# A change to a kernel

A Trainium2 kernel in Tile. Each change is traced through the code before it is run; then its result is given, and at the end why.

## The inputs

From the reference program:

~~~python
kernel_name = 'mk_adaln_d1_jaxref_r4_9a39cb'
~~~

The reference program's inputs, by name, type and shape:

~~~text
L0_attn_x: float32 [2, 1024, 1024]
L0_attn_wq: float32 [1024, 1024]
L0_attn_wk: float32 [1024, 1024]
L0_attn_wv: float32 [1024, 1024]
L0_attn_wo: float32 [1024, 1024]
L0_ffn_W_base: float32 [1024, 1024]
L0_ffn_b_base: float32 [1024]
L0_ffn_W_gate: float32 [8, 1024]
L0_ffn_W_thr: float32 [1024]
L0_ffn_b_thr: float32 [1]
L0_ffn_A_w: float32 [8, 16, 1024]
L0_ffn_B_w: float32 [8, 1024, 16]
L0_c: float32 [2, 1024]
L0_wmod: float32 [1024, 6144]
~~~

## The kernel

This version passes the check below. Parts that the changes do not touch are left out, as marked.

~~~python
import math
from contextlib import ExitStack
import concourse.bass as bass
import concourse.tile as tile
from concourse import mybir
from concourse.masks import make_identity
from concourse._compat import with_exitstack
F32 = mybir.dt.float32
F32R = mybir.dt.float32r
BF16 = mybir.dt.bfloat16
AF = mybir.ActivationFunctionType
ALU = mybir.AluOpType
AX = mybir.AxisListType
PSUM = mybir.MemoryType.PSUM if hasattr(mybir, "MemoryType") else bass.MemoryType.PSUM
DRAM = bass.MemoryType.DRAM
P = 128
D = 1024
NB = 2
S = 1024
KB = 8
NG = 8
CH = 512
SCALE = 1.0 / math.sqrt(32.0)
# ... lines 24 to 30 stand in the diff
    ctx: ExitStack,
    tc: tile.TileContext,
    x: bass.AP,
    wqkv: bass.AP,
    wo: bass.AP,
    wf: bass.AP,
    wfz: bass.AP,
    bw: bass.AP,
    cT: bass.AP,
    wmod: bass.AP,
    bbase: bass.AP,
    bthr: bass.AP,
    ropec: bass.AP,
    ropes: bass.AP,
    out: bass.AP,
):
    nc = tc.nc
    PE, ACT, DVE, POOL = nc.tensor, nc.scalar, nc.vector, nc.gpsimd
    dma = nc.sync.dma_start
    cp = ctx.enter_context(tc.tile_pool(name="cp", bufs=1))
    dr = ctx.enter_context(tc.tile_pool(name="dr", bufs=1, space=DRAM))
    ps = ctx.enter_context(tc.tile_pool(name="ps", bufs=1, space=PSUM))
    ACT.preload_act_table_set("natural_log_exp_and_others")
# ... lines 54 to 111 stand in the diff
            out=maskb[:, S - P :], in_=maskb[:, S - P :], pattern=[[-1, P]],
            compare_op=ALU.is_ge, fill=NEG, base=0, channel_multiplier=1,
        )
        maskt = ap.tile([P, P], BF16, name="maskt")
        POOL.memset(maskt, 0.0)
        POOL.affine_select(
            out=maskt, in_=maskt, pattern=[[1, P]],
            compare_op=ALU.is_ge, fill=NEG, base=0, channel_multiplier=-1,
        )
        rc = ap.tile([P, S], F32, name="rc")
        rs = ap.tile([P, S], F32, name="rs")
        KSt = [
            [ap.tile([98, 4, CH], F32R, name=f"ks_{i}_{c}") for c in range(2)] for i in range(2)
        ]
# ... lines 126 to 220 stand in the diff
                for wi, xi in ((0, 0), (0, 1), (1, 0)):
                    yield
                    PE.matmul(
# ... lines 224 to 245 stand in the diff
                parts = (hi, hi, lo)
            else:
                dst = KSt[n % 2][c]
                parts = (hi, lo, hi)
            for j, s in enumerate(parts):
                for h in range(4):
                    dma(
# ... lines 253 to 258 stand in the diff
            ls = ap.tile([P, 16], F32, name=f"ls_{n}_{c}", tag="ls", bufs=2)
            for i in range(4):
                keys = (4 * c + i + 1) * P
                for h in range(4):
                    yield
                    s1 = ps.tile([P, S], F32, name=f"s1_{n}_{c}_{i}_{h}", tag="s1", bufs=2)
                    for kc in range(c + 1):
                        lim = min(CH, keys - kc * CH)
                        wd = max(lim, 256)
                        PE.matmul(
                            s1[:, kc * CH : kc * CH + wd],
                            q[0:96, h, i * P : (i + 1) * P],
                            KSt[n % 2][kc][0:96, h, 0:wd],
                            start=True, stop=True,
                        )
                    col = h * 4 + i
                    DVE.tensor_tensor_reduce(
                        out=s1[:, 0:keys], in0=s1[:, 0:keys], in1=maskb[:, S - keys :],
# ... lines 277 to 307 stand in the diff
            pv = ps.tile([P, CH], F32, name=f"pv_{n}_{c}", tag="pv")
            nk = 4 * c + 4
            def values(kb, pt, q0):
                for h in range(4):
                    PE.matmul(
                        pv[32 * h : 32 * h + 32, q0:],
                        V[n, kb // 4][:, kb % 4, 32 * h : 32 * h + 32],
# ... lines 315 to 334 stand in the diff
                        KSt[n % 2][kb // 4][:, h, (kb % 4) * P : (kb % 4 + 1) * P],
                        q[:, h, m0:], start=True, stop=True,
                    )
# ... lines 338 to 361 stand in the diff
            return gen
        def step(gen, k):
# ... lines 364 to 406 stand in the diff
        bt = fp.tile([P, 1], F32, name="bt")
        dma(bt, bthr)
        wz_cols = ((0, NF, 0), (NF, NF, 1), (2 * NF, 256, 2))
        st = {}
        def wo_block(t):
            b, tb = t // 8, t % 8
            c, o = tb // 4, (tb % 4) * P
            if tb == 0:
# ... lines 415 to 421 stand in the diff
            for j in range(2):
                y = ps.tile([P, CH], F32, name=f"y_{t}_{j}", tag="s2", bufs=2)
                i = 0
                for kb in range(KB):
                    for wi, xi in ((0, 0), (1, 0), (0, 1)):
                        PE.matmul(
                            y, at[:, xi, kb, :], wo_t[j][:, wi, kb, :],
                            start=(i == 0), stop=(i == 23),
                        )
                        i += 1
                yg = fp.tile([P, CH], F32, name=f"yg_{t}_{j}", tag="yg", bufs=2)
                sl = slice(j * CH, (j + 1) * CH)
                DVE.tensor_tensor(yg, y, st["ga", b][:, sl], ALU.mult)
                POOL.tensor_tensor(xt[:, sl], xt[:, sl], yg, ALU.add)
            st["x1", t] = xt
            xn = fp.tile([P, D], F32, name=f"xn_{t}", tag="ot", bufs=2)
            layernorm(fp, xn, xt, f"f{t}")
# ... lines 439 to 449 stand in the diff
            hT = st["hT", t]
            z = ps.tile([P, CH], F32, name=f"z_{t}", tag="pv")
            xy = ps.tile([P, 2, CH], F32, name=f"xy_{t}", tag="s1", bufs=2)
            accs = [xy[:, 0], xy[:, 1], z]
            def main(acc, wt, width):
                i = 0
                for kb in range(KB):
                    for wi, xi in ((0, 0), (1, 0), (0, 1)):
                        PE.matmul(
                            acc[:, 0:width], hT[:, xi, kb, :], wt[:, wi, kb, :],
                            start=(i == 0), stop=False, skip_group_check=True,
                        )
                        i += 1
            main(z, wz_t, ZC)
            hg = fp.tile([P, 138], F32, name=f"hg_{t}", tag="hg", bufs=2)
            ACT.copy(hg, z[:, 256:ZC])
            sm = fp.tile([P, 8], F32, name=f"sm_{t}", tag="sm", bufs=2)
            gt = fp.tile([P, 8], F32, name=f"gt_{t}", tag="gt", bufs=2)
            lgt = hg[:, 128:136]
            DVE.tensor_reduce(out=sm[:, 0:1], in_=lgt, axis=AX.X, op=ALU.max, negate=True)
            ACT.activation(gt, lgt, AF.Exp, bias=sm[:, 0:1], accum_out=sm[:, 1:2])
            DVE.tensor_tensor(sm[:, 2:3], hg[:, 136:137], bt, ALU.add)
            ACT.activation(sm[:, 3:4], sm[:, 2:3], AF.Exp, scale=-1.0)
            DVE.tensor_scalar(sm[:, 3:4], sm[:, 3:4], 1.0, None, ALU.add)
            DVE.reciprocal(sm[:, 3:4], sm[:, 3:4])
            DVE.tensor_scalar(sm[:, 3:4], sm[:, 3:4], 0.125, None, ALU.mult)
            DVE.reciprocal(sm[:, 1:2], sm[:, 1:2])
            DVE.tensor_scalar(gt, gt, sm[:, 1:2], sm[:, 3:4], ALU.mult, ALU.subtract)
            DVE.tensor_scalar(gt, gt, 0.0, None, ALU.max)
            DVE.tensor_reduce(out=sm[:, 4:5], in_=gt, axis=AX.X, op=ALU.add)
            DVE.tensor_scalar(sm[:, 5:6], sm[:, 4:5], 0.0, None, ALU.is_equal)
            DVE.tensor_tensor(sm[:, 4:5], sm[:, 4:5], sm[:, 5:6], ALU.add)
            DVE.reciprocal(sm[:, 4:5], sm[:, 4:5])
            DVE.tensor_scalar(gt, gt, sm[:, 4:5], 2.0, ALU.mult, ALU.mult)
            hw = fp.tile([P, 8, 16], F32, name=f"hw_{t}", tag="hw", bufs=2)
            DVE.tensor_tensor(
                hw, hg[:, 0:128].rearrange("p (e r) -> p e r", e=8),
                gt.rearrange("p (e o) -> p e o", o=1).broadcast_to([P, 8, 16]), ALU.mult,
            )
            main(accs[0], wf_t[0], NF)
            main(accs[1], wf_t[1], NF)
            st["hw", t] = (hw, accs)
        def moe_block(t):
            b, tb = t // 8, t % 8
            hw, accs = st["hw", t]
            pt = ps.tile([P, P], F32, name=f"hp_{t}", tag="pj")
            PE.transpose(pt, hw.rearrange("p e r -> p (e r)"), ident)
            ht = fp.tile([P, 2, P], F32R, name=f"ht_{t}", tag="ht", bufs=2)
            DVE.tensor_copy(ht[:, 0, :], pt)
            DVE.tensor_tensor(ht[:, 1, :], pt, ht[:, 0, :].bitcast(F32), ALU.subtract)
            ot = fp.tile([P, D], F32, name=f"ot_{t}", tag="ot", bufs=2)
            for off, width, a in wz_cols:
                for i, (wi, xi) in enumerate(((0, 0), (1, 0), (0, 1))):
                    PE.matmul(
                        accs[a][:, 0:width], ht[:, xi, :], bw_h[:, wi, off : off + width],
                        start=False, stop=(i == 2), skip_group_check=True,
                    )
                sl = slice(off, off + width)
                DVE.tensor_tensor(ot[:, sl], accs[a][:, 0:width], bb[:, sl], ALU.add)
                POOL.tensor_tensor(ot[:, sl], ot[:, sl], st["gb", b][:, sl], ALU.mult)
                POOL.tensor_tensor(ot[:, sl], ot[:, sl], st["x1", t][:, sl], ALU.add)
            dma(out[b, tb * P : (tb + 1) * P, :], ot)
        NT = 16
        wo_block(0)
        tr_block(0)
        for t in range(NT):
            if t + 1 < NT:
                wo_block(t + 1)
            ffn_block(t)
            if t + 1 < NT:
                tr_block(t + 1)
            moe_block(t)
def _layout(inp):
    import numpy as np
    f = lambda n: np.asarray(inp["L0_" + n])
    ac = np.ascontiguousarray
    wqkv = np.stack([f("attn_" + n) for n in ("wq", "wk", "wv")])
    wqkv = wqkv.reshape(3, KB, P, NG, P).transpose(0, 3, 2, 1, 4)
    wo = f("attn_wo").reshape(KB, P, 2, CH).transpose(2, 1, 0, 3)
    wbT = f("ffn_W_base").T
    aT = f("ffn_A_w").reshape(P, D).T
    rest = np.concatenate(
        [
            wbT[:, 2 * NF :], aT, f("ffn_W_gate").T, f("ffn_W_thr")[:, None],
            np.zeros((D, 1), np.float32),
# ... lines 535 to 537 left out
    wf = wbT[:, : 2 * NF].reshape(KB, P, 2, NF).transpose(2, 1, 0, 3)
    wfz = rest.reshape(KB, P, ZC).transpose(1, 0, 2)
    bw = f("ffn_B_w").transpose(0, 2, 1).reshape(P, D)
    cT = f("c").reshape(NB, KB, P).transpose(2, 1, 0)
# ... lines 542 to 546 left out
    ropec = np.tile(cos, (4, 1)).astype(np.float32)
    ropes = np.tile(sin, (4, 1)).astype(np.float32)
    arrs = [
        f("attn_x"), wqkv, wo, wf, wfz, bw, cT, f("wmod"),
        np.broadcast_to(f("ffn_b_base"), (P, D)),
        np.broadcast_to(f("ffn_b_thr"), (P, 1)), ropec, ropes,
    ]
    return [ac(a) for a in arrs]
def kernel(**inputs):
# ... lines 556 to 560 left out
    for i, a in enumerate(_layout(inputs)):
        arrays[f"in_{i}_dram"] = a
        args.append(
            nc.dram_tensor(f"in_{i}_dram", a.shape, mybir.dt.from_np(a.dtype), kind="ExternalInput").ap()
        )
    args.append(nc.dram_tensor("out_0_dram", (NB, S, D), F32, kind="ExternalOutput").ap())
# ... lines 567 to 570 left out
~~~

## The check

Each version is built for the chip and then run in the instruction-level simulator with its race detector on. The run must end, and the outputs must be finite and agree with the reference within bounds. A version can fail by a data race, a semaphore race, a deadlock, NaN or inf, wrong values, a read of memory that it has not written, or a refusal by the build. The simulator fills memory that was never written with NaN and refuses most reads of bytes that still belong to an earlier tile. Tile gives a tile its slot at its first write; tiles of one tag take their slots in the order in which the code first writes them, while other ready work may be reordered; a deadlock over slots is found when the kernel is built.

## Change 1, to the kernel above

~~~diff
--- before.py
+++ after.py
@@ -24,7 +24,7 @@
 EPS = 1e-5
 NEG = -1e30
 ZC = 394
-DEL, LT, VT, PVT, FT = 6, 2, 1, 0, 15
+DEL, FO, RT = 7, 3, 3
 NF = 384
 @with_exitstack
 def adaln_block_kernel(
@@ -54,58 +54,131 @@
     ident = cp.tile([P, P], F32, name="ident")
     make_identity(nc, ident)
     modc = cp.tile([P, 4, KB, NB], F32, name="modc")
+    cst = cp.tile([P, KB, 32], F32, name="cst")
     aT_d = dr.tile([NB, 2, P, 2, NG, CH], F32, name="aT_d")
+    xs_d = dr.tile([2, P, 2, KB, CH], F32, name="xs_d")
     g_d = dr.tile([4, D], F32, name="g_d")
-    def split_rows(dst_hi, dst_lo, src, eng_hi, eng_lo):
-        if eng_hi is ACT:
-            ACT.copy(dst_hi, src)
-        else:
-            eng_hi.tensor_copy(dst_hi, src)
-        eng_lo.tensor_tensor(dst_lo, src, dst_hi.bitcast(F32), ALU.subtract)
-    def rstd_of(pool, mv, tag):
-        v = pool.tile([P, 1], F32, name="v_" + tag, tag="st_v", bufs=2)
-        DVE.tensor_scalar(v, mv[:, 1:2], EPS, None, ALU.add)
-        y = pool.tile([P, 1], F32, name="y_" + tag, tag="st_y", bufs=2)
-        ACT.activation(y, v, AF.Ln)
-        ACT.activation(y, y, AF.Exp, scale=-0.5)
-        t = pool.tile([P, 1], F32, name="t_" + tag, tag="st_t", bufs=2)
-        for _ in range(2):
-            DVE.tensor_tensor(t, y, y, ALU.mult)
-            DVE.tensor_tensor(t, t, v, ALU.mult)
-            DVE.tensor_scalar(t, t, -0.5, 1.5, ALU.mult, ALU.add)
-            DVE.tensor_tensor(y, y, t, ALU.mult)
-        return y
-    def layernorm(pool, dst, src, tag):
+    def split(dst_hi, dst_lo, src, lo_eng):
+        DVE.tensor_copy(dst_hi, src)
+        lo_eng.tensor_tensor(dst_lo, src, dst_hi.bitcast(F32), ALU.subtract)
+    def ln_stats(pool, src, tag):
         st = pool.tile([P, 2, 6], F32, name="bst_" + tag, tag="st_b", bufs=2)
         for j in range(2):
             DVE.bn_stats(st[:, j, :], src[:, j * CH : (j + 1) * CH])
-        mv = pool.tile([P, 2], F32, name="mv_" + tag, tag="st_m", bufs=2)
-        DVE.bn_aggr(mv, st)
-        r = rstd_of(pool, mv, tag)
-        DVE.tensor_scalar(dst, src, mv[:, 0:1], r, ALU.subtract, ALU.mult)
-    def ln_transposed(pool, src, sa, ca, b, dst, tag, tags, ftag, fbufs, lo_eng):
-        for j in range(2):
-            pt = ps.tile([P, 4, P], F32, name=f"tr_{tag}_{j}", tag=tags[j % len(tags)])
-            for i in range(4):
-                kb = 4 * j + i
-                PE.transpose(pt[:, i, :], src[:, kb * P : (kb + 1) * P], ident)
-            full = pool.tile([P, 4, P], F32, name=f"fu_{tag}_{j}", tag=ftag, bufs=fbufs)
-            for i in range(4):
-                kb = 4 * j + i
-                if i % 2 == 0:
-                    ACT.activation(
-                        full[:, i, :], pt[:, i, :], AF.Identity,
-                        bias=modc[:, sa, kb, b : b + 1], scale=modc[:, ca, kb, b : b + 1],
-                    )
-                else:
-                    DVE.tensor_scalar(
-                        full[:, i, :], pt[:, i, :],
-                        modc[:, ca, kb, b : b + 1], modc[:, sa, kb, b : b + 1],
-                        ALU.mult, ALU.add,
-                    )
-            split_rows(dst(0, 4 * j), dst(1, 4 * j), full, DVE, lo_eng)
+        mv = pool.tile([P, 4], F32, name="mv_" + tag, tag="st_m", bufs=2)
+        DVE.bn_aggr(mv[:, 0:2], st)
+        DVE.tensor_scalar(mv[:, 1:2], mv[:, 1:2], EPS, None, ALU.add)
+        return mv
+    def ln_root(mv):
+        ACT.activation(mv[:, 2:3], mv[:, 1:2], AF.Ln)
+        ACT.activation(mv[:, 2:3], mv[:, 2:3], AF.Exp, scale=-0.5)
+    def ln_apply(mv, dst, src):
+        y, t = mv[:, 2:3], mv[:, 3:4]
+        DVE.scalar_tensor_tensor(t, y, mv[:, 1:2], y, ALU.mult, ALU.mult)
+        DVE.tensor_scalar(t, t, -0.5, 1.5, ALU.mult, ALU.add)
+        DVE.tensor_tensor(y, y, t, ALU.mult)
+        DVE.tensor_scalar(dst, src, mv[:, 0:1], y, ALU.subtract, ALU.mult)
+    def layernorm(pool, dst, src, tag):
+        mv = ln_stats(pool, src, tag)
+        ln_root(mv)
+        ln_apply(mv, dst, src)
+    def modulate(dst, src, sa, ca, kb, b, eng):
+        if eng is ACT:
+            ACT.activation(
+                dst, src, AF.Identity,
+                bias=modc[:, sa, kb, b : b + 1], scale=modc[:, ca, kb, b : b + 1],
+            )
+        else:
+            eng.tensor_scalar(
+                dst, src, modc[:, ca, kb, b : b + 1], modc[:, sa, kb, b : b + 1],
+                ALU.mult, ALU.add,
+            )
+    def transposes(name, src, j, tag, bufs=1):
+        pt = ps.tile([P, 4, P], F32, name=name, tag=tag, bufs=bufs)
+        for i in range(4):
+            k0 = (4 * j + i) * P
+            PE.transpose(pt[:, i, :], src[:, k0 : k0 + P], ident)
+        return pt
+    def mod_unit(pm, kb, wm):
+        for j in range(4):
+            PE.matmul(
+                pm[32 * j : 32 * j + 32, :], cst[:, kb, :], wm[:, j * CH : (j + 1) * CH],
+                start=(kb == 0), stop=(kb == KB - 1), tile_position=(0, 32 * j),
+            )
+    def mod_columns(mr, half, which, plus, tag, bufs):
+        pt = transposes(f"mt_{which}", mr, 0, tag, bufs)
+        for jj in range(2):
+            j = 2 * half + jj
+            DVE.tensor_scalar(
+                modc[:, which, 4 * jj : 4 * jj + 4, :], pt[:, :, 32 * j : 32 * j + NB],
+                plus, None, ALU.add,
+            )
+    def mod_gates(pool, tag, mr, half, row):
+        a = pool.tile([P, CH], F32, name=f"ga_{row}", tag=tag, bufs=2)
+        s = pool.tile([P, CH], F32, name=f"gs_{row}", tag=tag, bufs=2)
+        DVE.tensor_scalar(s, mr, 0.0, 2.0, ALU.is_ge, ALU.mult)
+        DVE.tensor_scalar(s, s, 1.0, None, ALU.subtract)
+        DVE.tensor_tensor(a, mr, s, ALU.mult)
+        DVE.tensor_scalar(a, a, 0.25, None, ALU.max)
+        DVE.tensor_tensor(a, a, s, ALU.mult)
+        for jj in range(2):
+            j = 2 * half + jj
+            dma(g_d[row : row + NB, jj * CH : (jj + 1) * CH], a[32 * j : 32 * j + NB, :])
+    def wm_load(pool, gr, kb, tag, bufs):
+        wm = pool.tile([P, 2048], F32, name=f"wm_{gr}_{kb}", tag=tag, bufs=bufs)
+        dma(wm, wmod[kb * P : (kb + 1) * P, gr * 2048 : (gr + 1) * 2048])
+        return wm
+    ra = ctx.enter_context(tc.tile_pool(name="ra", bufs=1, side="right"))
+    xT = {}
+    def x_tiles(b, c):
+        xT[b, c] = ra.tile([P, 2, KB, CH], F32R, name=f"xT_{b}_{c}", tag=f"xT{c}")
+    with ExitStack() as pctx:
+        pp = pctx.enter_context(tc.tile_pool(name="pp", bufs=1))
+        c_sb = pp.tile([P, KB, NB], F32, name="c_sb")
+        dma(c_sb, cT)
+        xts = [pp.tile([P, D], F32, name=f"x_0_{tb}", tag="xp", bufs=4) for tb in range(8)]
+        for tb in range(4):
+            dma(xts[tb], x[0, tb * P : (tb + 1) * P, :])
+        wms = [wm_load(pp, 0, kb, "wm", 4) for kb in range(KB)]
+        for tb in range(4, 8):
+            dma(xts[tb], x[0, tb * P : (tb + 1) * P, :])
+        e_sb = pp.tile([P, KB, NB], F32, name="e_sb")
+        ACT.activation(e_sb, c_sb, AF.Exp, scale=-1.0)
+        DVE.tensor_scalar(e_sb, e_sb, 1.0, None, ALU.add)
+        DVE.reciprocal(e_sb, e_sb)
+        DVE.memset(cst, 0.0)
+        DVE.tensor_tensor(cst[:, :, 0:NB], c_sb, e_sb, ALU.mult)
+        xn = [pp.tile([P, KB, CH], F32, name=f"xnT_{c}") for c in range(2)]
+        def normalise(c):
+            for tb in range(4 * c, 4 * c + 4):
+                layernorm(pp, xts[tb], xts[tb], f"0_{tb}")
+                o = (tb % 4) * P
+                for j in range(2):
+                    pt = transposes(f"tr_0_{tb}_{j}", xts[tb], j, "s1", 2)
+                    dst = xn[c][:, 4 * j : 4 * j + 4, o : o + P]
+                    if j == 0:
+                        ACT.copy(dst, pt)
+                    else:
+                        DVE.tensor_copy(dst, pt)
+        def apply_mod(c):
+            x_tiles(0, c)
+            for kb in range(KB):
+                modulate(xn[c][:, kb, :], xn[c][:, kb, :], 0, 1, kb, 0, DVE if kb % 2 else ACT)
+                split(xT[0, c][:, 0, kb, :], xT[0, c][:, 1, kb, :], xn[c][:, kb, :],
+                      POOL if kb % 3 == 2 else DVE)
+        normalise(0)
+        pm = ps.tile([P, CH], F32, name="pm_0", tag="pv")
+        for kb in range(KB):
+            mod_unit(pm, kb, wms[kb])
+        mr = pp.tile([P, CH], F32, name="mr_0")
+        DVE.tensor_copy(mr, pm)
+        mod_columns(mr, 1, 1, 1.0, "s2", 2)
+        mod_columns(mr, 0, 0, 0.0, "s2", 2)
+        apply_mod(0)
+        normalise(1)
+        apply_mod(1)
     with ExitStack() as actx:
-        ap = actx.enter_context(tc.tile_pool(name="ap", bufs=1))
+        ap = actx.enter_context(tc.tile_pool(name="ap", bufs=1, reuse_waits="tile"))
         maskb = ap.tile([P, S], BF16, name="maskb")
         POOL.memset(maskb, 0.0)
         POOL.affine_select(
@@ -126,95 +199,28 @@
         for i in range(2):
             for c in range(2):
                 POOL.memset(KSt[i][c][96:98].bitcast(F32), 1.0)
-        c_sb = ap.tile([P, KB, NB], F32, name="c_sb")
-        dma(c_sb, cT)
-        e_sb = ap.tile([P, KB, NB], F32, name="e_sb")
-        ACT.activation(e_sb, c_sb, AF.Exp, scale=-1.0)
-        DVE.tensor_scalar(e_sb, e_sb, 1.0, None, ALU.add)
-        DVE.reciprocal(e_sb, e_sb)
-        cst = ap.tile([P, KB, 32], F32, name="cst")
-        DVE.memset(cst, 0.0)
-        DVE.tensor_tensor(cst[:, :, 0:NB], c_sb, e_sb, ALU.mult)
-        def mod_group(gr):
-            pm = ps.tile([P, CH], F32, name=f"pm_{gr}", tag="pv")
-            for kb in range(KB):
-                wm = ap.tile([P, 2048], F32, name=f"wm_{gr}_{kb}", tag="pt", bufs=2)
-                dma(wm, wmod[kb * P : (kb + 1) * P, gr * 2048 : (gr + 1) * 2048])
-                for j in range(4):
-                    PE.matmul(
-                        pm[32 * j : 32 * j + 32, :], cst[:, kb, :], wm[:, j * CH : (j + 1) * CH],
-                        start=(kb == 0), stop=(kb == KB - 1), tile_position=(0, 32 * j),
-                    )
-            mr = ap.tile([P, CH], F32, name=f"mr_{gr}", tag="t1", bufs=2)
-            DVE.tensor_copy(mr, pm)
-            def columns(half, which, plus):
-                pt = ps.tile([P, 4, P], F32, name=f"mt_{gr}_{which}", tag="s2", bufs=2)
-                for t in range(4):
-                    PE.transpose(pt[:, t, :], mr[:, t * P : (t + 1) * P], ident)
-                for jj in range(2):
-                    j = 2 * half + jj
-                    DVE.tensor_scalar(
-                        modc[:, which, 4 * jj : 4 * jj + 4, :], pt[:, :, 32 * j : 32 * j + NB],
-                        plus, None, ALU.add,
-                    )
-            def gates(half, row):
-                a = ap.tile([P, CH], F32, name=f"ga_{gr}", tag="t2", bufs=2)
-                s = ap.tile([P, CH], F32, name=f"gs_{gr}", tag="t2", bufs=2)
-                DVE.tensor_scalar(s, mr, 0.0, 2.0, ALU.is_ge, ALU.mult)
-                DVE.tensor_scalar(s, s, 1.0, None, ALU.subtract)
-                DVE.tensor_tensor(a, mr, s, ALU.mult)
-                DVE.tensor_scalar(a, a, 0.25, None, ALU.max)
-                DVE.tensor_tensor(a, a, s, ALU.mult)
-                for jj in range(2):
-                    j = 2 * half + jj
-                    dma(
-                        g_d[row : row + NB, jj * CH : (jj + 1) * CH], a[32 * j : 32 * j + NB, :]
-                    )
-            if gr == 0:
-                columns(0, 0, 0.0)
-                columns(1, 1, 1.0)
-            elif gr == 1:
-                gates(0, 0)
-                columns(1, 2, 0.0)
-            else:
-                columns(0, 3, 1.0)
-                gates(1, 2)
-        xT = {}
-        def load_batch(b):
-            for c in range(2):
-                xT[b, c] = ap.tile([P, 2, KB, CH], F32R, name=f"xT_{b}_{c}", tag=f"xT{c}")
-            for tb in range(8):
-                xt = ap.tile([P, D], F32, name=f"x_{b}_{tb}", tag="wraw", bufs=2)
-                dma(xt, x[b, tb * P : (tb + 1) * P, :])
-                layernorm(ap, xt, xt, f"{b}_{tb}")
-                c, o = tb // 4, (tb % 4) * P
-                ln_transposed(
-                    ap, xt, 0, 1, b,
-                    lambda hl, k0: xT[b, c][:, hl, k0 : k0 + 4, o : o + P],
-                    f"{b}_{tb}", ["pj", "pj"], "t1", 2, POOL,
-                )
-        def load_w(n, w):
-            g = n % NG
-            raw = ap.tile([P, KB, P], F32, name=f"wr_{n}_{w}", tag="wraw", bufs=2)
-            dma(raw, wqkv[w, g])
-            wt = ap.tile([P, 2, KB, P], F32R, name=f"w_{n}_{w}", tag="w", bufs=3)
-            split_rows(wt[:, 0], wt[:, 1], raw, ACT, POOL)
-            return wt
-        QS, V, W = {}, {}, {}
-        later = []
-        def v_transpose(n, c, vt):
-            pt = ps.tile([P, 4, P], F32, name=f"vp_{n}_{c}", tag="s2", bufs=2)
-            for t in range(4):
-                PE.transpose(pt[:, t, :], vt[:, t * P : (t + 1) * P], ident)
-            V[n, c] = ap.tile([P, 4, P], F32, name=f"v_{n}_{c}", tag="v", bufs=4)
-            DVE.tensor_copy(V[n, c], pt)
+        NS = NB * NG
+        QS, V, W, RAW = {}, {}, {}, {}
         SWAP = [i ^ 1 for i in range(32)]
+        acts, tq = {}, []
+        now = [0, 0]
+        def at(dt, pos, fn):
+            acts.setdefault((now[0] + dt, pos), []).append(fn)
+        def run(pos):
+            now[1] = pos
+            q = acts.get((now[0], pos), [])
+            while q:
+                q.pop(0)()
+        def fetch_w(n, w):
+            RAW[n, w] = ra.tile([P, KB, P], F32, name=f"wr_{n}_{w}", tag="wraw", bufs=2)
+            dma(RAW[n, w], wqkv[w, n % NG])
+        def split_w(n, w):
+            wt = ra.tile([P, 2, KB, P], F32R, name=f"w_{n}_{w}", tag="w", bufs=3)
+            split(wt[:, 0], wt[:, 1], RAW[n, w], POOL)
+            W[n, w] = wt
         def proj(n, w, c):
             b = n // NG
-            if (n, w) not in W:
-                W[n, w] = load_w(n, w)
-            wt = W[n, w]
-            xt = xT[b, c]
+            wt, xt = W[n, w], xT[b, c]
             pj = ps.tile([P, CH], F32, name=f"pj_{n}_{w}_{c}", tag="pj")
             i = 0
             for kb in range(KB):
@@ -224,22 +230,26 @@
                         pj, wt[:, wi, kb, :], xt[:, xi, kb, :], start=(i == 0), stop=(i == 23)
                     )
                     i += 1
+            at(1, 0, lambda: evac(n, w, c, pj))
+        def evac(n, w, c, pj):
+            t1 = ap.tile([P, CH], F32, name=f"t1_{n}_{w}_{c}", tag="t1", bufs=2)
+            ACT.copy(t1, pj)
             if w == 2:
-                vt = ap.tile([P, CH], F32, name=f"vt_{n}_{c}", tag="t1", bufs=2)
-                ACT.copy(vt, pj)
-                later.append((VT, lambda: v_transpose(n, c, vt)))
+                tq.append((1, now[0] + 1, lambda: v_transpose(n, c, t1)))
                 return
+            at(0, 3, lambda: rotate(n, w, c, t1))
+        def rotate(n, w, c, t1):
             sl = slice(c * CH, (c + 1) * CH)
-            t1 = ap.tile([P, CH], F32, name=f"t1_{n}_{w}_{c}", tag="t1", bufs=2)
             t2 = ap.tile([P, CH], F32, name=f"t2_{n}_{w}_{c}", tag="t2", bufs=2)
-            DVE.stream_shuffle(t2, pj, SWAP)
-            ACT.copy(t1, pj)
+            DVE.stream_shuffle(t2, t1, SWAP)
+            POOL.tensor_tensor(t2, t2, rs[:, sl], ALU.mult)
             POOL.tensor_tensor(t1, t1, rc[:, sl], ALU.mult)
-            POOL.tensor_tensor(t2, t2, rs[:, sl], ALU.mult)
             POOL.tensor_tensor(t1, t1, t2, ALU.add)
+            at(RT, 3, lambda: stack(n, w, c, t1))
+        def stack(n, w, c, t1):
             hi = ap.tile([P, CH], F32R, name=f"hi_{n}_{w}_{c}", tag="hi", bufs=2)
             lo = ap.tile([P, CH], F32R, name=f"lo_{n}_{w}_{c}", tag="lo", bufs=2)
-            split_rows(hi, lo, t1, ACT, DVE)
+            split(hi, lo, t1, DVE)
             if w == 0:
                 dst = ap.tile([98, 4, CH], F32R, name=f"qs_{n}_{c}", tag="qs", bufs=3)
                 QS[n, c] = dst
@@ -253,6 +263,12 @@
                         dst[32 * j : 32 * j + 32, h, :].bitcast(F32),
                         s[32 * h : 32 * h + 32, :].bitcast(F32),
                     )
+        def v_transpose(n, c, vt):
+            pt = transposes(f"vp_{n}_{c}", vt, 0, "s2", 2)
+            def copy():
+                V[n, c] = ap.tile([P, 4, P], F32, name=f"v_{n}_{c}", tag="v", bufs=4)
+                DVE.tensor_copy(V[n, c], pt)
+            at(1, 0, copy)
         def pass1(n, c):
             q = QS[n, c]
             nm = ap.tile([P, 16], F32, name=f"nm_{n}_{c}", tag="nm", bufs=2)
@@ -277,31 +293,39 @@
                         scale=-SCALE, scalar=3e38, op0=ALU.add, op1=ALU.min,
                         accum_out=nm[:, col : col + 1],
                     )
-                    ACT.activation(
-                        s1[:, 0:keys], s1[:, 0:keys], AF.Exp, bias=nm[:, col : col + 1],
-                        scale=-1.0, accum_out=ls[:, col : col + 1],
-                    )
-            later.append((LT, lambda: row_sums(n, c, q, nm, ls)))
-        def row_sums(n, c, q, nm, ls):
+                    def expo(s1=s1, keys=keys, col=col):
+                        ACT.activation(
+                            s1[:, 0:keys], s1[:, 0:keys], AF.Exp, bias=nm[:, col : col + 1],
+                            scale=-1.0, accum_out=ls[:, col : col + 1],
+                        )
+                    at(1, 2, expo)
             lg = ap.tile([P, 16], F32, name=f"lg_{n}_{c}", tag="lg", bufs=2)
             ex = ap.tile([P, 16], F32, name=f"ex_{n}_{c}", tag="ex", bufs=2)
-            ACT.activation(lg, ls, AF.Ln)
-            ACT.activation(ex, lg, AF.Exp, scale=-1.0)
-            DVE.tensor_tensor(ex, ex, ls, ALU.mult)
-            DVE.scalar_tensor_tensor(lg, ex, -1.0, lg, ALU.add, ALU.add)
-            DVE.tensor_tensor(nm, nm, lg, ALU.subtract)
-            DVE.tensor_scalar(nm, nm, 1.0 / SCALE, None, ALU.mult)
-            pt = ps.tile([16, P], F32, name=f"lt_{n}_{c}", tag="s2", bufs=2)
-            PE.transpose(pt, nm, ident)
-            lr = ap.tile([16, 2, P], F32R, name=f"lr_{n}_{c}", tag="lr", bufs=2)
-            DVE.tensor_copy(lr[:, 0, :], pt)
-            DVE.tensor_tensor(lr[:, 1, :], pt, lr[:, 0, :].bitcast(F32), ALU.subtract)
-            ld = dr.tile([2, 16, P], F32, name=f"ld_{n}_{c}", tag="ld", bufs=2)
-            dma(ld.rearrange("s a q -> a s q"), lr.bitcast(F32))
-            dma(
-                q[96:98].rearrange("s h t -> s (h t)").bitcast(F32),
-                ld.rearrange("s a q -> s (a q)"),
-            )
+            def logs():
+                ACT.activation(lg, ls, AF.Ln)
+                ACT.activation(ex, lg, AF.Exp, scale=-1.0)
+                DVE.tensor_scalar(nm, nm, 1.0 / SCALE, None, ALU.mult)
+            def combine():
+                DVE.tensor_tensor(ex, ex, ls, ALU.mult)
+                DVE.scalar_tensor_tensor(lg, ex, -1.0, lg, ALU.add, ALU.add)
+                DVE.scalar_tensor_tensor(nm, lg, -1.0 / SCALE, nm, ALU.mult, ALU.add)
+            def rows():
+                pt = ps.tile([16, P], F32, name=f"lt_{n}_{c}", tag="s2", bufs=2)
+                PE.transpose(pt, nm, ident)
+                lr = ap.tile([16, 2, P], F32R, name=f"lr_{n}_{c}", tag="lr", bufs=2)
+                def store():
+                    DVE.tensor_copy(lr[:, 0, :], pt)
+                    DVE.tensor_tensor(lr[:, 1, :], pt, lr[:, 0, :].bitcast(F32), ALU.subtract)
+                    ld = dr.tile([2, 16, P], F32, name=f"ld_{n}_{c}", tag="ld", bufs=2)
+                    dma(ld.rearrange("s a q -> a s q"), lr.bitcast(F32))
+                    dma(
+                        q[96:98].rearrange("s h t -> s (h t)").bitcast(F32),
+                        ld.rearrange("s a q -> s (a q)"),
+                    )
+                at(1, 0, store)
+            at(1, 3, logs)
+            at(2, 3, combine)
+            at(2, 3, lambda: tq.append((0, now[0] + 1, rows)))
         def pass2(n, c):
             b, g = n // NG, n % NG
             q = QS[n, c]
@@ -315,20 +339,23 @@
                         pt[:, h, q0:],
                         start=(kb == 0), stop=(kb == nk - 1), tile_position=(0, 32 * h),
                     )
-                if kb < nk - 1:
-                    return
+                if kb == nk - 1:
+                    at(1, 0, store)
+            def store():
                 hi = ap.tile([P, CH], F32R, name=f"ah_{n}_{c}", tag="hi", bufs=2)
                 lo = ap.tile([P, CH], F32R, name=f"al_{n}_{c}", tag="lo", bufs=2)
-                DVE.tensor_copy(hi, pv)
+                ACT.copy(hi, pv)
                 DVE.tensor_tensor(lo, pv, hi.bitcast(F32), ALU.subtract)
                 dma(aT_d[b, c, :, 0, g, :], hi.bitcast(F32))
                 dma(aT_d[b, c, :, 1, g, :], lo.bitcast(F32))
             for kb in range(nk):
                 q0 = max(0, kb - 4 * c) * P
                 m0 = min(q0, 256)
-                pt = ap.tile([P, 4, CH], F32, name=f"pt_{n}_{c}_{kb}", tag="pt", bufs=2)
+                pt = None
                 for h in range(4):
                     yield
+                    if h == 0:
+                        pt = ap.tile([P, 4, CH], F32, name=f"pt_{n}_{c}_{kb}", tag="pt", bufs=2)
                     s2 = ps.tile([P, CH], F32, name=f"s2_{n}_{c}_{kb}_{h}", tag="s2", bufs=2)
                     PE.matmul(
                         s2[:, m0:],
@@ -338,24 +365,57 @@
                     if kb >= 4 * c:
                         DVE.tensor_tensor(s2[:, q0 : q0 + P], s2[:, q0 : q0 + P], maskt, ALU.add)
                     ACT.activation(pt[:, h, q0:], s2[:, q0:], AF.Exp, scale=SCALE)
-                later.append((PVT, lambda kb=kb, pt=pt, q0=q0: values(kb, pt, q0)))
-        def run_all(gen):
-            for _ in gen:
-                pass
-        mod_group(0)
-        dma(rc, ropec)
-        dma(rs, ropes)
-        load_batch(0)
-        mod_group(1)
-        mod_group(2)
-        NS = NB * NG
+                at(1, 4, lambda kb=kb, pt=pt, q0=q0: values(kb, pt, q0))
+        def prep(tb):
+            xt = ra.tile([P, D], F32, name=f"x_1_{tb}", tag="wraw", bufs=2)
+            dma(xt, x[1, tb * P : (tb + 1) * P, :])
+            box = {}
+            def stats():
+                box["mv"] = ln_stats(ap, xt, f"1_{tb}")
+            def half(j):
+                pt = transposes(f"tr_1_{tb}_{j}", xt, j, "s2", 2)
+                def take():
+                    full = ap.tile([P, 4, P], F32, name=f"fu_{tb}_{j}", tag="t1", bufs=2)
+                    for i in range(4):
+                        modulate(full[:, i, :], pt[:, i, :], 0, 1, 4 * j + i, 1, DVE)
+                    hi = ap.tile([P, 4, P], F32R, name=f"xh_{tb}_{j}", tag="hi", bufs=2)
+                    lo = ap.tile([P, 4, P], F32R, name=f"xl_{tb}_{j}", tag="lo", bufs=2)
+                    split(hi, lo, full, POOL)
+                    c, o = tb // 4, (tb % 4) * P
+                    for s, v in ((0, hi), (1, lo)):
+                        dma(xs_d[c, :, s, 4 * j : 4 * j + 4, o : o + P], v.bitcast(F32))
+                at(1, 0, take)
+            at(3, 3, stats)
+            at(4, 3, lambda: ln_root(box["mv"]))
+            at(5, 3, lambda: ln_apply(box["mv"], xt, xt))
+            at(5, 3, lambda: tq.extend((2, now[0] + 1, lambda j=j: half(j)) for j in range(2)))
+        def reload(c):
+            x_tiles(1, c)
+            for s in range(2):
+                dma(xT[1, c][:, s].bitcast(F32), xs_d[c, :, s])
+        def mod_late(gr, pool, tag, bufs, ptag, gate, col):
+            pm = ps.tile([P, CH], F32, name=f"pm_{gr}", tag=ptag)
+            box = {}
+            def unit(kb):
+                if kb == 0:
+                    for k in range(bufs):
+                        box[k] = wm_load(pool, gr, k, tag, bufs)
+                mod_unit(pm, kb, box[kb])
+                if kb + bufs < KB:
+                    box[kb + bufs] = wm_load(pool, gr, kb + bufs, tag, bufs)
+                if kb == KB - 1:
+                    at(1, 3, rows)
+            def rows():
+                mr = ap.tile([P, CH], F32, name=f"mr_{gr}", tag="t1", bufs=2)
+                ACT.copy(mr, pm)
+                mod_gates(ap, "t2", mr, *gate)
+                at(1, 4, lambda: mod_columns(mr, *col, "s1", 2))
+            return unit
         def filler(s):
             n, c = s // 2 + 1, s % 2
             if n >= NS or n < 0:
                 return
-            if c == 0 and n % NG == 0:
-                load_batch(n // NG)
-            for w, cc in (((0, 0), (1, 0), (1, 1)), ((2, 0), (0, 1), (2, 1)))[c]:
+            for w, cc in (((0, 0), (1, 0), (2, 0)), ((1, 1), (0, 1), (2, 1)))[c]:
                 yield from proj(n, w, cc)
         def primed(gen):
             next(gen, None)
@@ -364,43 +424,80 @@
             for _ in range(k):
                 if next(gen, "end") == "end":
                     return
-        run_all(filler(-2))
-        second = []
-        with tc.manual_schedule(engines={mybir.EngineType.PE}):
-            for tick in range(-16, 32 * NS + DEL + 40):
+        FILL = [5, 5, 5, 5, 4, 5, 5, 5, 5, 4, 4, 4, 4, 4, 4, 4]
+        T0 = -32 - FO
+        now[0] = T0
+        dma(rc, ropec)
+        dma(rs, ropes)
+        for w in (0, 1):
+            fetch_w(0, w)
+            split_w(0, w)
+        at(2, 3, lambda: (fetch_w(0, 2), split_w(0, 2)))
+        g1 = mod_late(1, ap, "pt", 2, "pv", (0, 0), (1, 2, 0.0))
+        for kb in range(KB):
+            at(10 + 3 * kb, 4, lambda kb=kb: g1(kb))
+        for n in range(1, NS):
+            base = 32 * (n - 2) + 16 - FO - T0
+            at(base + 2, 3, lambda n=n: fetch_w(n, 1))
+            at(base + 6, 3, lambda n=n: (split_w(n, 1), fetch_w(n, 0)))
+            at(base + 12, 3, lambda n=n: (split_w(n, 0), fetch_w(n, 2)))
+            at(base + 18, 3, lambda n=n: split_w(n, 2))
+        for tb in range(8):
+            at(22 * tb + 6 - T0, 3, lambda tb=tb: prep(tb))
+        at(32 * (NG - 2) + 17 - FO - T0, 3, lambda: reload(0))
+        at(32 * (NG - 1) + 1 - FO - T0, 3, lambda: reload(1))
+        first = fill = second = iter(())
+        rate = 1
+        ENG = {mybir.EngineType.PE, mybir.EngineType.Activation, mybir.EngineType.DVE}
+        with tc.manual_schedule(engines=ENG):
+            for tick in range(T0, 32 * NS + DEL + 4):
+                now[0] = tick
                 s, u = tick // 16, tick % 16
                 if u == 0:
-                    fill = primed(filler(s))
-                    first = primed(pass1((s + 1) // 2, (s + 1) % 2)) if s + 1 < 2 * NS else iter(())
-                    fdone = 0
-                if tick - DEL >= 0 and (tick - DEL) % 16 == 0 and (tick - DEL) // 16 < 2 * NS:
+                    s1_ = s + 1
+                    first = primed(pass1(s1_ // 2, s1_ % 2)) if 0 <= s1_ < 2 * NS else iter(())
+                if (tick + FO) % 16 == 0:
+                    fill = primed(filler((tick + FO) // 16))
+                if tick >= DEL and (tick - DEL) % 16 == 0 and (tick - DEL) // 16 < 2 * NS:
                     q = (tick - DEL) // 16
-                    second.append((primed(pass2(q // 2, q % 2)), 1 + q % 2))
+                    second = primed(pass2(q // 2, q % 2))
+                    rate = 1 + q % 2
+                run(0)
+                step(second, rate)
+                run(2)
+                run(3)
+                run(4)
+                ready = sorted((j for j in tq if j[1] <= tick), key=lambda j: j[:2])
+                if ready:
+                    tq.remove(ready[0])
+                    ready[0][2]()
                 step(first, 1)
-                for gen, r in second[-1:]:
-                    step(gen, r)
-                due = [a for t, a in later if t <= 0]
-                later[:] = [(t - 1, a) for t, a in later if t > 0]
-                want = min(72, -(-72 * (u + 1) // FT))
-                half = (want - fdone) // 2
-                step(fill, half)
-                for a in due:
-                    a()
-                step(fill, want - fdone - half)
-                fdone = want
+                step(fill, FILL[(tick + FO) % 16])
+                run(6)
+        assert not any(acts.values()), [k for k, v in acts.items() if v]
     with ExitStack() as fctx:
         fp = fctx.enter_context(tc.tile_pool(name="fp", bufs=1))
-        def load_split(name, src, shape):
-            t = fp.tile([P, 2, *shape], F32R, name=name)
+        pm = ps.tile([P, CH], F32, name="pm_2", tag="pj")
+        for kb in range(KB):
+            mod_unit(pm, kb, wm_load(ra, 2, kb, "w", 3))
+        mr = fp.tile([P, CH], F32, name="mr_2", tag="yg", bufs=2)
+        ACT.copy(mr, pm)
+        mod_columns(mr, 0, 3, 1.0, "s2", 2)
+        mod_gates(fp, "ot", mr, 1, 2)
+        def load_split(name, src, shape, pool, tag, bufs=1):
+            t = pool.tile([P, 2, *shape], F32R, name=name, tag=tag, bufs=bufs)
             for kb in range(shape[0]):
-                raw = fp.tile([P, shape[1]], F32, name=f"r_{name}_{kb}", tag="raw", bufs=3)
+                raw = ra.tile([P, shape[1]], F32, name=f"r_{name}_{kb}", tag="wraw", bufs=2)
                 dma(raw, src[:, kb, :])
-                split_rows(t[:, 0, kb, :], t[:, 1, kb, :], raw, ACT, DVE)
+                hi = t[:, 0, kb, :]
+                ACT.copy(hi, raw)
+                eng = POOL if kb % 3 == 2 else DVE
+                eng.tensor_tensor(t[:, 1, kb, :], raw, hi.bitcast(F32), ALU.subtract)
             return t
-        wo_t = [load_split(f"wo{j}", wo[j], [KB, CH]) for j in range(2)]
-        wz_t = load_split("wz", wfz, [KB, ZC])
-        wf_t = [load_split(f"wf{j}", wf[j], [KB, NF]) for j in range(2)]
-        bw_t = load_split("bw", bw.rearrange("p (o n) -> p o n", o=2), [2, CH])
+        wo_t = [load_split(f"wo{j}", wo[j], [KB, CH], ra, f"xT{j}") for j in range(2)]
+        wz_t = load_split("wz", wfz, [KB, ZC], fp, "wz")
+        wf_t = [load_split(f"wf{j}", wf[j], [KB, NF], fp, f"wf{j}") for j in range(2)]
+        bw_t = load_split("bw", bw.rearrange("p (o n) -> p o n", o=2), [2, CH], ra, "w", 3)
         bw_h = bw_t.rearrange("p s o n -> p s (o n)")
         bb = fp.tile([P, D], F32, name="bb")
         dma(bb, bbase)
@@ -415,7 +512,7 @@
                 for row, nm_ in ((b, "ga"), (2 + b, "gb")):
                     st[nm_, b] = fp.tile([P, D], F32, name=f"{nm_}_{b}", tag=nm_)
                     dma(st[nm_, b], g_d[row : row + 1, :].partition_broadcast(P))
-            at = fp.tile([P, 2, NG, P], F32R, name=f"at_{t}", tag="at", bufs=1)
+            at = ra.tile([P, 2, NG, P], F32R, name=f"at_{t}", tag="w", bufs=3)
             dma(at.bitcast(F32), aT_d[b, c, :, :, :, o : o + P])
             xt = fp.tile([P, D], F32, name=f"xt_{t}", tag="xt", bufs=2)
             dma(xt, x[b, tb * P : (tb + 1) * P, :])
@@ -439,11 +536,13 @@
             st["xn", t] = xn
         def tr_block(t):
             b = t // 8
-            hT = fp.tile([P, 2, KB, P], F32R, name=f"hT_{t}", tag="hT", bufs=1)
-            ln_transposed(
-                fp, st["xn", t], 2, 3, b, lambda hl, k0: hT[:, hl, k0 : k0 + 4, :],
-                f"f{t}", ["pj", "pj"], "yg", 2, DVE,
-            )
+            hT = ra.tile([P, 2, KB, P], F32R, name=f"hT_{t}", tag="w", bufs=3)
+            for j in range(2):
+                pt = transposes(f"tr_f{t}_{j}", st["xn", t], j, "pj")
+                full = fp.tile([P, 4, P], F32, name=f"fu_f{t}_{j}", tag="yg", bufs=2)
+                for i in range(4):
+                    modulate(full[:, i, :], pt[:, i, :], 2, 3, 4 * j + i, b, DVE if j else ACT)
+                split(hT[:, 0, 4 * j : 4 * j + 4, :], hT[:, 1, 4 * j : 4 * j + 4, :], full, DVE)
             st["hT", t] = hT
         def ffn_block(t):
             b, tb = t // 8, t % 8
~~~

### Trace

1. Hunks in order.
 - Constants: DEL 6→7, FO=3, RT=3.
 - Setup: `cst` moves to `cp`; new DRAM `xs_d`; layernorm is cut into stats/root/apply; right-side pool `ra` holds tags xT0, xT1, wraw, w; pool `pp` prepares batch 0.
 - `ap`: actions keyed by (tick, position), queue `tq`; projection, rotation, stacking and V transposes are delayed.
 - pass1/pass2: `expo`, `logs`, `combine`, `rows`, `store` are delayed.
 - New `prep`, `reload`, `mod_late`; PE, ACT and DVE are all in manual order.
 - FFN: the wo and bw weights, `at` and `hT` use the xT and w slots of `ra`.

2. Space, in bytes per partition.
 - `cp`: 512+256+1024=1792.
 - `ra`: 2×32768 + 2×4096 + 3×8192 = 98304.
 - `ap`: masks 2304, rc/rs 8192, KSt 32768, t1/t2/hi/lo 16384, qs 24576, v 8192, nm/ls/lg/ex 512, lr 2048, pt 16384, statistics padded to 192; total 111552. The sum is 211648.
 - The Trainium skill gives about 208 KiB usable (224 minus 16), so about 1,200 remain.
 - `fp`: wz 25216, wf 49152, ot 8192, bb/ga/gb 12288, xt 8192, yg 4096, hg 1152, sm/gt 128, hw 1024, ht 2048, the rest 224; total 111712, and 211808 with the others. It fits.
 - PSUM: s1 four banks, s2 two, pj one, pv one: eight.

3. Prologue. Are the `wms` loads, eight over four slots and traced before any matmul, a cycle? wm_4 waits for the kb=0 matmuls, which need only `cst` and wm_0. x_4 waits for the transposes of x_0, which need neither. No cycle. `mod_columns` writes modc rows 1 and 0 before `apply_mod(0)` reads them. In `ln_apply`, (y·v)·y, then −0.5t+1.5, then y·t is one Newton step; the refinement is quadratic, so losing the second step costs little.

4. Filler arithmetic. FILL is eight 5s and eight 4s, 72 = 3×24. Cumulative counts reach 24 at index 4, 48 at index 9, 72 at index 15. Each `evac` (`at(1, 0, ...)`) therefore runs at position 0 of the tick whose later `step(fill, ...)` first writes the next pj. One pj bank suffices.

5. Weights, with R=32(n−1). Splits fall at R−13 (w=1), R−7 (w=0), R−1 (w=2). First uses are R+1, R−3, R+6, so every `W[n, w]` exists. The previous group's last uses are R−15, R−10, R−4, each before the split that takes its slot. For n=0, W0 and W1 precede the loop, and W2 comes at −33 against use at −26. RAW holds one wraw slot at a time and `prep` the other, every 22 ticks.

6. K and V. K(n,0) is stacked at 32n−22 and K(n,1) at 32n−11. The last reader of that buffer, pass2(n−2,1), ends at 32n−26; pass1(n,0) starts at 32n−16 and pass1(n,1) at 32n. Ordered both ways. V(n,0) is copied near 32n−17 and V(n,1) near 32n−1; pass2(n,0) starts at 32n+7, and V(n,*) is finished by 32n+39, before V(n+2,0) near 32n+47. Four slots hold.

7. Q slots, three. QS(n+1,0) is stacked at 32n+5, position 3. Live then: (n,0), (n,1), and (n−1,1), whose pass2 runs 32n−9 to 32n+6. Is the fourth tile a deadlock? Its first write is a `dma(` on the sync queue, outside ENG. The tick 32n+6 matmuls that free (n−1,1) read older q and K and do not need this DMA. Could DVE or ACT stall first on hi/lo? The stacked pair holds one slot of each tag; before `step(second, rate)` at 32n+6 only one `take`, at position 0, can ask for another, and it needs an earlier pair whose DMAs are independent. pass2's `store` comes at 32n+8. The first consumer, pass1(n+1,0), is at 32n+16. This is a delay, not a cycle.

8. pass1(p) occupies 16p−16 to 16p−1. The last `expo` is at 16p position 2, `logs` at 16p position 3, `combine` at 16p+1, `rows` at 16p+2 by priority 0, `store` at 16p+3. pass2(p) reads q rows 96:98 from 16p+7. The expression nm/SCALE − (lg+ex−1)/SCALE equals the old one. nm spans two passes over two slots. s1 is released by `expo` at position 2 before the next s1, so `mod_columns` on s1 at tick −2 position 4 finds a slot.

9. pass2: at rate 2, units at a and a+1 are read by `values` at a+2; the third pt is first written at a+4. The last values come at 16p+23 position 4 and `store` at 16p+24 position 0; the next pv is first written at 16p+25 or later. s2: each `tq` transpose is consumed at the next tick's position 0, before new s2 tiles. `mod_late` uses pv and pt from −25 to −3, before pass2 starts at 7.

10. t1, two slots: an evacuated tile lives three ticks, evacuations are five or six apart, and `full` lives within one call. At −3, the V tile and `mr_1` make exactly two. The t2 gates are two tiles with no rotation at that tick.

11. Batch 1: the last `prep` is at 160 and its stores land soon after. xT[0,0] is last read at 204 and reloaded at 206; xT[0,1] at 220 and 222. Fillers ask for the new tiles at 221 and 237. The loop ends at 522, after the last store at 520, so the assertion over `acts` holds.

12. FFN: `bw_t` keeps one w slot for good. With slots from a free pool, at and hT share the other two: hT_1 follows `wo_block(1)` and `ffn_block(0)`, and at_2 needs only earlier releases. POOL reads only SBUF in the new splits, so no PSUM operand reaches it.

13. No fault was found. The riskiest access is the QS write at 32n+5 with three live tiles; `ENG`, which leaves the DMA queue out, together with `step(second, rate)` at 32n+6, closes it. Space is close but fits. The forecast is a pass, with slot deadlock the main residual risk.

Verdict before the run: it passes the check (chance of passing: 77 in 100).

### Result

The version passed the check.

## Why change 1 passed

A near version deadlocked:

~~~text
DeadlockException: Deadlock detected!
Tile wr_2_2_1406 (needed by I-1407, InstDMACopy from kernel.py::216) is waiting for a slot of tag 'wraw' of pool 'ra' (bufs=2); all of that tag's slots are held by wr_2_0_1274, wr_2_1_1178.
Tile s2_0_0_2_0_1173 (needed by I-1174, InstMatmult from kernel.py::358) is waiting for a slot of tag 's2' of pool 'ps' (bufs=2); all of that tag's slots are held by tr_1_0_1_1153, vp_1_0_1158.
If the tiles on a line above must be live at the same time, raise bufs= for their tag or give some of them another tag.
  line 661, in kernel: with tile.TileContext(nc) as tc:
~~~

From that version to this one (the hunks that bear on the fault; 5 others are left out):

~~~diff
--- before.py
+++ after.py
@@ -203,5 +203,5 @@
         QS, V, W, RAW = {}, {}, {}, {}
         SWAP = [i ^ 1 for i in range(32)]
-        acts = {}
+        acts, tq = {}, []
         now = [0, 0]
         def at(dt, pos, fn):
@@ -236,9 +236,11 @@
             ACT.copy(t1, pj)
             if w == 2:
-                at(1, 4, lambda: v_transpose(n, c, t1))
+                tq.append((1, now[0] + 1, lambda: v_transpose(n, c, t1)))
                 return
+            at(0, 3, lambda: rotate(n, w, c, t1))
+        def rotate(n, w, c, t1):
             sl = slice(c * CH, (c + 1) * CH)
             t2 = ap.tile([P, CH], F32, name=f"t2_{n}_{w}_{c}", tag="t2", bufs=2)
-            DVE.stream_shuffle(t2, pj, SWAP)
+            DVE.stream_shuffle(t2, t1, SWAP)
             POOL.tensor_tensor(t2, t2, rs[:, sl], ALU.mult)
             POOL.tensor_tensor(t1, t1, rc[:, sl], ALU.mult)
@@ -267,5 +269,5 @@
                 V[n, c] = ap.tile([P, 4, P], F32, name=f"v_{n}_{c}", tag="v", bufs=4)
                 DVE.tensor_copy(V[n, c], pt)
-            at(1, 3, copy)
+            at(1, 0, copy)
         def pass1(n, c):
             q = QS[n, c]
@@ -383,10 +385,9 @@
                     for s, v in ((0, hi), (1, lo)):
                         dma(xs_d[c, :, s, 4 * j : 4 * j + 4, o : o + P], v.bitcast(F32))
-                at(1, 3, take)
+                at(1, 0, take)
             at(3, 3, stats)
             at(4, 3, lambda: ln_root(box["mv"]))
             at(5, 3, lambda: ln_apply(box["mv"], xt, xt))
-            at(6, 4, lambda: half(0))
-            at(8, 4, lambda: half(1))
+            at(5, 3, lambda: tq.extend((2, now[0] + 1, lambda j=j: half(j)) for j in range(2)))
         def reload(c):
             x_tiles(1, c)
@@ -467,4 +468,8 @@
                 run(3)
                 run(4)
+                ready = sorted((j for j in tq if j[1] <= tick), key=lambda j: j[:2])
+                if ready:
+                    tq.remove(ready[0])
+                    ready[0][2]()
                 step(first, 1)
                 step(fill, FILL[(tick + FO) % 16])
~~~

The weak place is the two-slot tag `s2`, shared by pass2's score tiles and delayed transposes while PE, ACT and DVE keep the written order.

In the near version `half(1)` of `prep(0)` (6+8) and the V transpose of group 1 (evacuated at 13) both ran at tick 14, position 4. They took both slots, as the message names: `tr_1_0_1` and `vp_1_0`. At tick 15 `step(second, rate)` asked for `s2_0_0_2_0` (kb=2, h=0, unit 8 from tick 7), but `take` and `copy` stood at position 3, after it. That unit's mask add, `DVE.tensor_tensor(s2[:, q0 : q0 + P], ...)`, precedes both on DVE and needs the missing tile. The message names holders and waiter; the DVE link is read from the code. The `wraw` wait is likely a follow-on.

Now `ready[0][2]()` issues one queued transpose per tick (halves at 12 and 13, V at 14), and `at(1, 0, ...)` puts each consumer before `step(second, rate)`. At most one slot is still held, and its release waits on no new score tile. The deciding rule comes from code and message: a slot's release must not stand, on an engine in manual order, behind work that needs that slot.

On a chip. No chip run of this version is shown, and a pass in the simulator leaves that open.

The trace in hindsight. Step 9 decided it: "each `tq` transpose is consumed at the next tick's position 0, before new s2 tiles". That is the very order whose absence blocked the near version; the limit of one queued transpose per tick, the other half, went unstated. One clause of step 5 is too strong: "RAW holds one wraw slot at a time" is not guaranteed, since the `fetch_w` DMA is outside `ENG` and can take a free slot before the earlier raw tile is split, and in the near version's message `wr_2_0` and `wr_2_1` hold both slots. The byte totals 211648 and 211808, the fill counts 24, 48 and 72, and the tick numbers recount correctly. The pass settles the QS doubt of step 7, the `wms` doubt of step 3 and the space margin of step 2, as far as the build and simulator go.

To carry over. When several delayed producers share a PSUM tag under a manual engine order, list the tick and position of each first write and each release, and check that no release stands behind work on its engine that waits for the same tag.
